# A change to a kernel

A Trainium2 kernel in raw Bass. Each change is traced through the code before it is run; then its result is given, and at the end why.

## The inputs

From the reference program:

~~~python
kernel_name = 'mk_xattn_ffn_d1_seqx_r8_11ee33'
~~~

The reference program's inputs, by name, type and shape:

~~~text
x: float32 [16, 64, 128]
ctx_1024: float32 [16, 64, 128]
L0_xattn_Wq: float32 [128, 128]
L0_xattn_bq: float32 [128]
L0_xattn_Wk: float32 [128, 128]
L0_xattn_bk: float32 [128]
L0_xattn_Wv: float32 [128, 128]
L0_xattn_bv: float32 [128]
L0_ffn_gate_w: float32 [8, 128]
L0_ffn_w1: float32 [8, 128, 128]
L0_ffn_b1: float32 [8, 128]
L0_ffn_w2: float32 [8, 128, 128]
L0_ffn_b2: float32 [8, 128]
L0_ffn_w3: float32 [8, 128, 128]
L0_ffn_b3: float32 [8, 128]
L0_ffn_sw1: float32 [256, 128]
L0_ffn_sw2: float32 [256, 128]
L0_ffn_sw3: float32 [128, 256]
~~~

## The kernel

This version passes the check below.

~~~python
from contextlib import ExitStack
import concourse.bass as bass
from concourse import mybir
F32 = mybir.dt.float32
F32R = mybir.dt.float32r
BF16 = mybir.dt.bfloat16
ALU = mybir.AluOpType
ACT = mybir.ActivationFunctionType
AX_X = mybir.AxisListType.X
P = 128
EPS = 1e-5
WARM_UP = 9
DMA = 16
PARTS, PART_ROWS = 3, 32
def xattn_moe_ffn_kernel(nc, x, ctx_t, project, value, routing, sw12_t, sw3_t, w13_t, w2_t, scores_dram, out_t):
    T = ctx_t.shape[1]
    NT = T // P
    G = 2
    HALF = T // G
    TH = NT // G
    S = 64
    E = w2_t.shape[0]
    C = sw3_t.shape[0]
    PAIRS = E // 2
    SCALE = 1.0 / float(P) ** 0.5
    assert P == 128 and HALF == 512 and C == 2 and E == 8
    with ExitStack() as ctx:
        def sb(name, shape, dt=F32):
            return ctx.enter_context(nc.sbuf_tensor(name, shape, dt))
        def sem(name):
            return ctx.enter_context(nc.semaphore(name))
        x_sb = sb("x_sb", [P, NT, P])
        ctx_sb = sb("ctx_sb", [P, T])
        project_sb = sb("project_sb", [P, 3 * P + 2])
        wk_sb, ident_sb, wq_sb = (project_sb[:, n * P:(n + 1) * P] for n in range(3))
        bk_sb, bq_sb = (project_sb[:, 3 * P + n:3 * P + n + 1] for n in range(2))
        value_sb = sb("value_sb", [P, 2 * P])
        wv_sb, bv_sb = value_sb[:, 0:P], value_sb[:, P:2 * P]
        routing_sb = sb("routing_sb", [P, P + 4 * E])
        b3_sb = routing_sb[:, 0:P]
        gate_sb = routing_sb[:, P:P + E]
        onehots_sb = routing_sb[:, P + E:P + 3 * E]
        rank_sb = routing_sb[:, P + 3 * E:P + 4 * E]
        sw12_sb = sb("sw12_sb", [P, 2 * C, P])
        sw3_sb = sb("sw3_sb", [P, C, P])
        ident_bf = sb("ident_bf", [P, P], BF16)
        stats = sb("stats", [P, 2, NT, 6])
        mean_var = sb("mean_var", [P, 2, NT, 2])
        var_eps = sb("var_eps", [P, 2, NT])
        rstd = sb("rstd", [P, 2, NT])
        minus_half = sb("minus_half", [P, NT])
        xn1 = sb("xn1", [P, NT, P])
        xn1_t = sb("xn1_t", [P, T])
        q_t, k_t = sb("q_t", [P, T]), sb("k_t", [P, T])
        v_sb = sb("v_sb", [P, NT, P])
        x_bv = sb("x_bv", [P, NT, P])
        score_max = sb("score_max", [P, NT])
        shifted = sb("shifted", [P, NT, S])
        probs = sb("probs", [P, NT, P])
        probs_t = sb("probs_t", [P, NT, P])
        prob_sum = sb("prob_sum", [P, NT])
        prob_rsum = sb("prob_rsum", [P, NT])
        x2 = sb("x2", [P, NT, P])
        xn2 = sb("xn2", [P, NT, P])
        x2_t = sb("x2_t", [P, T])
        xn2_t = sb("xn2_t", [P, T])
        small = {n: sb("route_" + n, [P, NT, E]) for n in (
            "shifted", "exp", "score", "eq", "key", "first", "rest", "second", "mask", "r1")}
        masked_by_expert = sb("masked_by_expert", [P, E, NT])
        small["masked"] = masked_by_expert[:, :, :].rearrange("p e t -> p t e")
        per_tile = {n: sb("route_" + n, [P, NT]) for n in (
            "lmax", "sum", "rsum", "key1", "max2", "key2")}
        route = sb("route", [P, NT, P], BF16)
        route_t = sb("route_t", [P, T], BF16)
        pick_score = sb("pick_score", [P, P], BF16)
        pick_b3 = sb("pick_b3", [P, E, P], BF16)
        b3_part = sb("b3_part", [P, P], BF16)
        b3_q1 = sb("b3_q1", [P, P], BF16)
        b3_r1 = sb("b3_r1", [P, P])
        b3_q2 = sb("b3_q2", [P, P], BF16)
        b3_r2 = sb("b3_r2", [P, P])
        warm = sb("warm", [P, HALF], BF16)
        table_load = sb("table_load", [P, 1])
        gate_act = sb("gate_act", [P, G * C, HALF])
        gated = sb("gated", [P, G * C, HALF])
        z_t = sb("z_t", [P, T])
        y_t = sb("y_t", [P, T])
        scores_t = sb("scores_t", [E * NT, P])
        score_rows = [sb(f"score_rows{p}", [P, T]) for p in range(2)]
        w13_raw = [sb(f"w13_raw{p}", [P, 2, P]) for p in range(2)]
        w13_hi = [sb(f"w13_hi{p}", [P, 2, P], F32R) for p in range(2)]
        w13_lo = [sb(f"w13_lo{p}", [P, 2, P], F32R) for p in range(2)]
        w2_sb = [sb(f"w2_sb{p}", [P, P + 2]) for p in range(2)]
        xs = [sb(f"xs{h}", [P, HALF]) for h in range(G)]
        xs_hi = [sb(f"xs_hi{h}", [P, HALF], F32R) for h in range(G)]
        xs_lo = [sb(f"xs_lo{h}", [P, HALF], F32R) for h in range(G)]
        hidden = [sb(f"hidden{h}", [P, HALF]) for h in range(G)]
        x3 = [sb(f"x3{h}", [P, HALF]) for h in range(G)]
        prod = [sb(f"prod{h}", [P, HALF]) for h in range(G)]
        bank = [ctx.enter_context(nc.psum_tensor(f"bank{i}", [P, 512], F32)) for i in range(8)]
        ps_k = ps_q = ps_x2t = ps_a1 = [bank[0], bank[1]]
        ps_v = ps_av = ps_a3 = [bank[2], bank[3]]
        ps_xn1t = ps_pt = ps_xn2t = ps_z = ps_a2 = [bank[4], bank[5]]
        ps_scores = ps_bcast = [bank[6], bank[7]]
        ps_logits = bank[7][:, 0:NT * E].rearrange("p (t e) -> p t e", e=E)
        ps_route_t = bank[7][:, :].bitcast(BF16)
        ps_scores_t = bank[2][0:E * NT, 0:P]
        ps_gate = lambda g, c: bank[g] if c == 0 else bank[6 + g]
        ps_up = lambda g, c: bank[2 + g] if c == 0 else bank[4 + g]
        ld = {n: sem("ld_" + n) for n in (
            "x0", "x1", "ctx0", "ctx1", "project", "value", "routing", "sw12", "sw3")}
        ld_w13 = [sem(f"ld_w13_{p}") for p in range(2)]
        ld_scores = [[sem(f"ld_scores_{p}_{h}") for h in range(G)] for p in range(2)]
        scores_stored = sem("scores_stored")
        ld_w2 = [sem(f"ld_w2_{p}") for p in range(2)]
        stored = sem("stored")
        y_last = [sem(f"y_last{h}") for h in range(G)]
        (kt_mm, v_mm, xn1t_mm, q_mm, scores_mm, pt_mm, av_mm, x2t_mm, xn2t_mm, logits_mm,
         gate_mm, up_mm, route_mm, bcast_mm, a1_mm, a3_mm, a2_mm) = (sem(n) for n in (
            "kt_mm", "v_mm", "xn1t_mm", "q_mm", "scores_mm", "pt_mm", "av_mm", "x2t_mm", "xn2t_mm", "logits_mm",
            "gate_mm", "up_mm", "route_mm", "bcast_mm", "a1_mm", "a3_mm", "a2_mm"))
        (kt_out, v_out, xn1t_out, q_out, exps, pt_out, x2t_out, xn2t_out, route_exp, silus,
         route_out, x3_out, xs_hi_out, w_hi_out, picks_score, ident_cast) = (sem(n) for n in (
            "kt_out", "v_out", "xn1t_out", "q_out", "exps", "pt_out", "x2t_out", "xn2t_out", "route_exp", "silus",
            "route_out", "x3_out", "xs_hi_out", "w_hi_out", "picks_score", "ident_cast"))
        (stat_dve, var_ready, xn1_ready, smax_ready, shift_ready, psum_ready, rsum_ready, x2_ready, xn2_ready,
         route_step, route_shift, route_rows, gated_ready, xs_out, xs_lo_out, prod_out) = (sem(n) for n in (
            "stat_dve", "var_ready", "xn1_ready", "smax_ready", "shift_ready", "psum_ready", "rsum_ready", "x2_ready",
            "xn2_ready", "route_step", "route_shift", "route_rows", "gated_ready", "xs_out", "xs_lo_out", "prod_out"))
        (warm_ready, table_loaded, masked_ready, scores_t_mm, scores_t_out, consts_ready, zeros_ready, var_eps_out, rstd_out, xbv_out, b3_step, pick_b3_ready, w_lo_out, y_out) = (
            sem(n) for n in (
                "warm_ready", "table_loaded", "masked_ready", "scores_t_mm", "scores_t_out", "consts_ready", "zeros_ready", "var_eps_out", "rstd_out", "xbv_out", "b3_step", "pick_b3_ready",
                "w_lo_out", "y_out"))
        tok = lambda g: slice(g * HALF, (g + 1) * HALF)
        tile = lambda t: slice(t * P, (t + 1) * P)
        tiles = lambda g: slice(g * TH, (g + 1) * TH)
        in_half = lambda t: slice((t % TH) * P, (t % TH + 1) * P)
        x_rows = x.rearrange("(t p) d -> p t d", p=P)
        block = ctx.enter_context(nc.Block())
        @block.sync
        def _(sp):
            sp.dma_start(x_sb[:, tiles(0), :], x_rows[:, tiles(0), :]).then_inc(ld["x0"], DMA)
            sp.dma_start(project_sb[:], project).then_inc(ld["project"], DMA)
            sp.dma_start(ctx_sb[:, tok(0)], ctx_t[:, tok(0)]).then_inc(ld["ctx0"], DMA)
            sp.dma_start(x_sb[:, tiles(1), :], x_rows[:, tiles(1), :]).then_inc(ld["x1"], DMA)
            sp.dma_start(value_sb[:], value).then_inc(ld["value"], DMA)
            sp.dma_start(ctx_sb[:, tok(1)], ctx_t[:, tok(1)]).then_inc(ld["ctx1"], DMA)
            sp.dma_start(routing_sb[:], routing).then_inc(ld["routing"], DMA)
            sp.dma_start(sw12_sb[:], sw12_t).then_inc(ld["sw12"], DMA)
            sp.dma_start(sw3_sb[:], sw3_t.rearrange("c h d -> h c d")).then_inc(ld["sw3"], DMA)
            for p in range(2):
                sp.dma_start(w13_raw[p][:], w13_t[p]).then_inc(ld_w13[p], DMA)
            sp.dma_start(w2_sb[0][:], w2_t[0]).then_inc(ld_w2[0], DMA)
            sp.wait_ge(scores_t_out, 1)
            sp.dma_start(scores_dram.rearrange("e (t p) -> (e t) p", p=P), scores_t[:]).then_inc(scores_stored, DMA)
            sp.wait_ge(scores_stored, DMA)
            def spread_scores(e, p, h):
                sp.dma_start(score_rows[p][:, tok(h)], scores_dram[e, tok(h)].to_broadcast([P, HALF])
                             ).then_inc(ld_scores[p][h], DMA)
            for h in range(G):
                spread_scores(slice(1, 2), 1, h)
            with sp.Fori(0, PAIRS - 1) as i:
                for p in range(2):
                    for h in range(G):
                        sp.wait_ge(xs_out, 4 * i + 2 * p + h + 1)
                        spread_scores(bass.ds(2 * i + p + 2, 1), p, h)
                    sp.wait_ge(w_lo_out, 2 * i + p + 1)
                    sp.dma_start(w13_raw[p][:], w13_t[bass.ds(2 * i + p + 2, 1)].rearrange("o d c h -> (o d) c h")
                                 ).then_inc(ld_w13[p], DMA)
                    sp.wait_ge(prod_out, G + 4 * i + 2 * p)
                    sp.dma_start(w2_sb[1 - p][:], w2_t[bass.ds(2 * i + p + 1, 1)].rearrange("o h d -> (o h) d")
                                 ).then_inc(ld_w2[1 - p], DMA)
            sp.wait_ge(prod_out, G + 2 * (E - 2))
            sp.dma_start(w2_sb[1][:], w2_t[E - 1]).then_inc(ld_w2[1], DMA)
            for h in range(G):
                sp.wait_ge(y_last[h], 1)
                sp.dma_start(out_t[:, tok(h)], y_t[:, tok(h)]).then_inc(stored, DMA)
            sp.wait_ge(stored, DMA * G)
        @block.gpsimd
        def _(pool):
            nc.gpsimd.memset(minus_half[:], -0.5).then_inc(consts_ready, 1)
            nc.gpsimd.memset(probs[:], 0.0).then_inc(zeros_ready, 1)
            nc.gpsimd.memset(route[:], 0.0).then_inc(zeros_ready, 1)
            def rsqrt_var(norm, g):
                pool.wait_ge(var_ready, G * norm + g + 1)
                nc.gpsimd.tensor_scalar(var_eps[:, norm, tiles(g)], mean_var[:, norm, tiles(g), 1], EPS, None,
                                        ALU.add).then_inc(var_eps_out, 1)
                pool.wait_ge(var_eps_out, G * norm + g + 1)
                pool.wait_ge(consts_ready, 1)
                nc.gpsimd.tensor_tensor(rstd[:, norm, tiles(g)], var_eps[:, norm, tiles(g)], minus_half[:, tiles(g)],
                                        ALU.pow).then_inc(rstd_out, 1)
            rsqrt_var(0, 0)
            rsqrt_var(0, 1)
            pool.wait_ge(ld["value"], DMA)
            for g in range(G):
                pool.wait_ge(ld[f"x{g}"], DMA)
                nc.gpsimd.tensor_tensor(x_bv[:, tiles(g), :], x_sb[:, tiles(g), :],
                                        bv_sb.unsqueeze(1).to_broadcast([P, TH, P]), ALU.add
                                        ).then_inc(xbv_out, 1)
            pool.wait_ge(ld["routing"], DMA)
            nc.gpsimd.tensor_copy(b3_q1[:], b3_sb).then_inc(b3_step, 1)
            pool.wait_ge(b3_step, 1)
            nc.gpsimd.tensor_tensor(b3_r1[:], b3_sb, b3_q1[:], ALU.subtract).then_inc(b3_step, 1)
            pool.wait_ge(b3_step, 2)
            nc.gpsimd.tensor_copy(b3_q2[:], b3_r1[:]).then_inc(b3_step, 1)
            pool.wait_ge(b3_step, 3)
            nc.gpsimd.tensor_tensor(b3_r2[:], b3_r1[:], b3_q2[:], ALU.subtract).then_inc(b3_step, 1)
            pool.wait_ge(b3_step, 4)
            nc.gpsimd.tensor_copy(b3_part[:], b3_r2[:]).then_inc(b3_step, 1)
            pool.wait_ge(b3_step, 5)
            nc.gpsimd.tensor_copy(b3_part[0:PART_ROWS, :], b3_q1[0:PART_ROWS, :]).then_inc(b3_step, 1)
            nc.gpsimd.tensor_copy(b3_part[PART_ROWS:2 * PART_ROWS, :], b3_q2[PART_ROWS:2 * PART_ROWS, :]
                                  ).then_inc(b3_step, 1)
            pool.wait_ge(b3_step, 7)
            nc.gpsimd.tensor_tensor(pick_b3[:], b3_part[:, :].unsqueeze(1).to_broadcast([P, E, P]),
                                    onehots_sb[:, E:2 * E].unsqueeze(2).to_broadcast([P, E, P]), ALU.mult
                                    ).then_inc(pick_b3_ready, 1)
            rsqrt_var(1, 0)
            rsqrt_var(1, 1)
            def split_low(e, p, i):
                pool.wait_ge(w_hi_out, e + 1)
                nc.gpsimd.tensor_tensor(w13_lo[p][:], w13_raw[p][:], w13_hi[p][:].bitcast(F32), ALU.subtract
                                        ).then_inc(w_lo_out, 1)
            split_low(0, 0, 0)
            for g in range(G):
                pool.wait_ge(prod_out, g + 1)
                pool.wait_ge(x2t_out, g + 1)
                nc.gpsimd.tensor_tensor(y_t[:, tok(g)], x2_t[:, tok(g)], z_t[:, tok(g)], ALU.add).then_inc(y_out, 1)
            def add_pair(i, last):
                for p in range(2):
                    for h in range(G):
                        s = 4 * i + 2 * p + h
                        if h == 0 and not (last and p == 1):
                            split_low(2 * i + p + 1, 1 - p, i)
                        if last and p == 1:
                            continue
                        pool.wait_ge(prod_out, G + s + 1)
                        pool.wait_ge(y_out, s + 1)
                        nc.gpsimd.tensor_tensor(y_t[:, tok(h)], y_t[:, tok(h)], prod[h][:], ALU.add
                                                ).then_inc(y_out, 1)
            with pool.Fori(0, PAIRS - 1) as i:
                add_pair(i, False)
            add_pair(PAIRS - 1, True)
        @block.scalar
        def _(act):
            act.wait_ge(ld["project"], DMA)
            nc.scalar.activation(ident_bf[:], ident_sb, ACT.Copy).then_inc(ident_cast, 1)
            def evac_k(g):
                act.wait_ge(kt_mm, g + 1)
                nc.scalar.activation(k_t[:, tok(g)], ps_k[g][:], ACT.Identity, bias=bk_sb
                                     ).then_inc(kt_out, 1)
            def evac_v(g):
                act.wait_ge(v_mm, g + 1)
                nc.scalar.activation(v_sb[:, tiles(g), :], ps_v[g][:].rearrange("p (t d) -> p t d", d=P), ACT.Copy
                                     ).then_inc(v_out, 1)
            def evac_xn1t(g):
                act.wait_ge(xn1t_mm, g + 1)
                nc.scalar.activation(xn1_t[:, tok(g)], ps_xn1t[g][:], ACT.Copy).then_inc(xn1t_out, 1)
            def evac_q(g):
                act.wait_ge(q_mm, g + 1)
                nc.scalar.activation(q_t[:, tok(g)], ps_q[g][:], ACT.Identity, bias=bq_sb
                                     ).then_inc(q_out, 1)
            def exp_scores(g):
                act.wait_ge(shift_ready, g + 1)
                for b in range(2):
                    rows = slice(b * S, (b + 1) * S)
                    nc.scalar.activation(probs[rows, tiles(g), rows], shifted[rows, tiles(g), :], ACT.Exp,
                                         scale=SCALE).then_inc(exps, 1)
            def evac_pt(g):
                act.wait_ge(pt_mm, g + 1)
                nc.scalar.activation(probs_t[:, tiles(g), :], ps_pt[g][:].rearrange("p (t d) -> p t d", d=P), ACT.Copy
                                     ).then_inc(pt_out, 1)
            def evac_xn2t(g):
                act.wait_ge(xn2t_mm, g + 1)
                nc.scalar.activation(xn2_t[:, tok(g)], ps_xn2t[g][:], ACT.Copy).then_inc(xn2t_out, 1)
            def evac_x2t(g):
                act.wait_ge(x2t_mm, g + 1)
                nc.scalar.activation(x2_t[:, tok(g)], ps_x2t[g][:], ACT.Copy).then_inc(x2t_out, 1)
            evac_k(0)
            evac_xn1t(0)
            evac_q(0)
            evac_k(1)
            evac_v(0)
            evac_xn1t(1)
            act.wait_ge(zeros_ready, 1)
            exp_scores(0)
            evac_q(1)
            evac_pt(0)
            evac_v(1)
            exp_scores(1)
            evac_pt(1)
            act.wait_ge(ld["routing"], DMA)
            nc.scalar.activation(pick_score[:], onehots_sb[:, 0:1].to_broadcast([P, P]), ACT.Copy
                                 ).then_inc(picks_score, 1)
            def shared_silu(g, c):
                act.wait_ge(gate_mm, C * g + c + 1)
                nc.scalar.activation(gate_act[:, C * g + c, :], ps_gate(g, c)[:], ACT.Silu).then_inc(silus, 1)
            evac_x2t(0)
            evac_xn2t(0)
            shared_silu(0, 0)
            evac_x2t(1)
            shared_silu(0, 1)
            evac_xn2t(1)
            nc.scalar.activation(table_load[:], ident_bf[:, 0:1], ACT.Exp).then_inc(table_loaded, 1)
            act.wait_ge(route_shift, 1)
            nc.scalar.activation(small["exp"][:], small["shifted"][:], ACT.Exp).then_inc(route_exp, 1)
            def split_high(e, p, loads):
                act.wait_ge(ld_w13[p], loads)
                nc.scalar.activation(w13_hi[p][:], w13_raw[p][:], ACT.Copy).then_inc(w_hi_out, 1)
            for c in range(C):
                shared_silu(1, c)
            split_high(0, 0, DMA)
            act.wait_ge(scores_t_mm, 1)
            nc.scalar.activation(scores_t[:], ps_scores_t, ACT.Copy).then_inc(scores_t_out, 1)
            act.wait_ge(route_mm, 1)
            for g in range(G):
                nc.scalar.activation(route_t[:, tok(g)], ps_route_t[:, tok(g)], ACT.Copy).then_inc(route_out, 1)
            def round_xs(s, h):
                act.wait_ge(xs_out, s + 1)
                nc.scalar.activation(xs_hi[h][:], xs[h][:], ACT.Copy).then_inc(xs_hi_out, 1)
            round_xs(0, 0)
            round_xs(1, 1)
            def expert_pair(i, last):
                for p in range(2):
                    e = 2 * i + p
                    for h in range(G):
                        s = 4 * i + 2 * p + h
                        if h == 0:
                            act.wait_ge(ld_w2[p], DMA * (i + 1))
                        act.wait_ge(a1_mm, s + 1)
                        act.wait_ge(a2_mm, s + 1)
                        nc.scalar.activation(hidden[h][:], ps_a1[h][:], ACT.Silu,
                                             bias=w2_sb[p][:, P:P + 1]).then_inc(silus, 1)
                        if h == 0 and not (last and p == 1):
                            split_high(e + 1, 1 - p, DMA * (i + 1 + p))
                        act.wait_ge(a3_mm, s + 1)
                        if not (last and p == 1):
                            round_xs(s + 2, h)
                        act.wait_ge(prod_out, s + 1)
                        nc.scalar.activation(x3[h][:], ps_a3[h][:], ACT.Copy).then_inc(x3_out, 1)
            with act.Fori(0, PAIRS - 1) as i:
                expert_pair(i, False)
            expert_pair(PAIRS - 1, True)
        @block.vector
        def _(dve):
            def stats_of(norm, t, src):
                nc.vector.bn_stats(stats[:, norm, t, :], src[:, t, :]).then_inc(stat_dve, 1)
            def aggregate(norm, t):
                dve.wait_ge(stat_dve, norm * NT + t + 1)
                ins = nc.vector.bn_aggr(mean_var[:, norm, t, :], stats[:, norm, t, :])
                if t % TH == TH - 1:
                    ins.then_inc(var_ready, 1)
            def normalise(norm, t, src, dst, ready):
                nc.vector.tensor_scalar(dst[:, t, :], src[:, t, :], mean_var[:, norm, t, 0:1],
                                        rstd[:, norm, t:t + 1], ALU.subtract, ALU.mult).then_inc(ready, 1)
            nc.vector.memset(warm[:], 0.0).then_inc(warm_ready, 1)
            for g in range(G):
                dve.wait_ge(ld[f"x{g}"], DMA)
                for t in range(g * TH, (g + 1) * TH):
                    stats_of(0, t, x_sb)
                for t in range(g * TH, (g + 1) * TH):
                    aggregate(0, t)
            for g in range(G):
                dve.wait_ge(rstd_out, g + 1)
                for t in range(g * TH, (g + 1) * TH):
                    normalise(0, t, x_sb, xn1, xn1_ready)
            def shift_scores(g):
                scores = ps_scores[g][:, 0:TH * S].rearrange("p (t k) -> p t k", k=S)
                dve.wait_ge(scores_mm, g + 1)
                nc.vector.reduce_max(score_max[:, tiles(g)], scores, AX_X).then_inc(smax_ready, 1)
                dve.wait_ge(smax_ready, g + 1)
                nc.vector.tensor_tensor(shifted[:, tiles(g), :], scores,
                                        score_max[:, tiles(g)].unsqueeze(2).to_broadcast([P, TH, S]),
                                        ALU.subtract).then_inc(shift_ready, 1)
            def sum_probs(g):
                for b in range(2):
                    rows = slice(b * S, (b + 1) * S)
                    dve.wait_ge(exps, 2 * g + b + 1)
                    nc.vector.reduce_sum(prob_sum[rows, tiles(g)], probs[rows, tiles(g), rows], AX_X
                                         ).then_inc(psum_ready, 1)
                dve.wait_ge(psum_ready, 2 * g + 2)
                nc.vector.reciprocal(prob_rsum[:, tiles(g)], prob_sum[:, tiles(g)]).then_inc(rsum_ready, 1)
            def x2_half(g):
                dve.wait_ge(rsum_ready, g + 1)
                dve.wait_ge(xbv_out, g + 1)
                dve.wait_ge(av_mm, g + 1)
                for t in range(g * TH, (g + 1) * TH):
                    nc.vector.scalar_tensor_tensor(out=x2[:, t, :], in0=ps_av[g][:, in_half(t)],
                                                   scalar=prob_rsum[:, t:t + 1], in1=x_bv[:, t, :],
                                                   op0=ALU.mult, op1=ALU.add).then_inc(x2_ready, 1)
                for t in range(g * TH, (g + 1) * TH):
                    dve.wait_ge(x2_ready, t + 1)
                    stats_of(1, t, x2)
                for t in range(g * TH, (g + 1) * TH):
                    aggregate(1, t)
            def xn2_half(g):
                dve.wait_ge(rstd_out, G + g + 1)
                for t in range(g * TH, (g + 1) * TH):
                    normalise(1, t, x2, xn2, xn2_ready)
            shift_scores(0)
            sum_probs(0)
            shift_scores(1)
            x2_half(0)
            sum_probs(1)
            xn2_half(0)
            x2_half(1)
            xn2_half(1)
            def shared_product(g, c):
                n = C * g + c
                dve.wait_ge(silus, n + 1)
                dve.wait_ge(up_mm, n + 1)
                nc.vector.tensor_tensor(gated[:, n, :], gate_act[:, n, :], ps_up(g, c)[:], ALU.mult
                                        ).then_inc(gated_ready, 1)
            steps = [0]
            def step(ins):
                steps[0] += 1
                ins.then_inc(route_step, 1)
                return steps[0]
            def after(n):
                dve.wait_ge(route_step, n)
            def over_experts(a):
                return a[:, :].unsqueeze(2).to_broadcast([P, NT, E])
            def first_of_equals(key, hot, eq_done, fill=()):
                after(eq_done)
                n = step(nc.vector.tensor_tensor(small["key"][:], small["eq"][:], ranks, ALU.mult))
                after(n)
                n = step(nc.vector.reduce_max(key[:], small["key"][:], AX_X))
                after(n)
                return step(nc.vector.tensor_tensor(hot[:], small["key"][:], over_experts(key), ALU.is_equal))
            shared_product(0, 0)
            shared_product(0, 1)
            ranks = rank_sb.unsqueeze(1).to_broadcast([P, NT, E])
            dve.wait_ge(ld["routing"], DMA)
            dve.wait_ge(logits_mm, NT)
            n = step(nc.vector.reduce_max(per_tile["lmax"][:], ps_logits, AX_X))
            after(n)
            nc.vector.tensor_tensor(small["shifted"][:], ps_logits, over_experts(per_tile["lmax"]), ALU.subtract
                                    ).then_inc(route_shift, 1)
            logits_read = step(nc.vector.tensor_tensor(small["eq"][:], ps_logits, over_experts(per_tile["lmax"]),
                                                       ALU.is_equal))
            first = first_of_equals(per_tile["key1"], small["first"], logits_read)
            dve.wait_ge(route_exp, 1)
            after(first)
            rest = step(nc.vector.scalar_tensor_tensor(out=small["rest"][:], in0=small["first"][:], scalar=-2.0,
                                                       in1=small["exp"][:], op0=ALU.mult, op1=ALU.add))
            total = step(nc.vector.reduce_sum(per_tile["sum"][:], small["exp"][:], AX_X))
            after(rest)
            top = step(nc.vector.reduce_max(per_tile["max2"][:], small["rest"][:], AX_X))
            after(total)
            inverse = step(nc.vector.reciprocal(per_tile["rsum"][:], per_tile["sum"][:]))
            after(top)
            equal = step(nc.vector.tensor_tensor(small["eq"][:], small["rest"][:], over_experts(per_tile["max2"]),
                                                 ALU.is_equal))
            after(inverse)
            step(nc.vector.tensor_tensor(small["score"][:], small["exp"][:], over_experts(per_tile["rsum"]), ALU.mult))
            second = first_of_equals(per_tile["key2"], small["second"], equal)
            after(second)
            n = step(nc.vector.tensor_tensor(small["mask"][:], small["first"][:], small["second"][:], ALU.add))
            after(n)
            dve.wait_ge(zeros_ready, 2)
            def part(p, c):
                return route[:, :, PART_ROWS * p + E * c:PART_ROWS * p + E * (c + 1)]
            nc.vector.tensor_tensor(small["masked"], small["score"][:], small["mask"][:], ALU.mult
                                    ).then_inc(masked_ready, 1)
            n = step(nc.vector.tensor_tensor(part(0, 0), small["score"][:], small["mask"][:], ALU.mult))
            after(n)
            dve.wait_ge(masked_ready, 1)
            step(nc.vector.tensor_tensor(small["r1"][:], small["masked"], part(0, 0), ALU.subtract))
            n = step(nc.vector.tensor_tensor(part(1, 0), small["masked"], part(0, 0), ALU.subtract))
            nc.vector.tensor_copy(route[:, :, :].rearrange("p t (q c) -> p t q c", c=PART_ROWS)[
                :, :, 0:PARTS, E:2 * E], small["mask"][:, :, :].unsqueeze(2).to_broadcast([P, NT, PARTS, E])
                ).then_inc(route_rows, 1)
            after(n)
            nc.vector.tensor_tensor(part(2, 0), small["r1"][:], part(1, 0), ALU.subtract).then_inc(route_rows, 1)
            def evac_z(g):
                dve.wait_ge(a2_mm, g + 1)
                nc.vector.tensor_copy(z_t[:, tok(g)], ps_z[g][:]).then_inc(prod_out, 1)
            def scale_tokens(h, scores):
                nc.vector.tensor_tensor(xs[h][:], xn2_t[:, tok(h)], scores, ALU.mult).then_inc(xs_out, 1)
            def scale_tokens_first(h):
                dve.wait_ge(bcast_mm, h + 1)
                scale_tokens(h, ps_bcast[h][:])
            def split_xs(s, h):
                dve.wait_ge(xs_hi_out, s + 1)
                nc.vector.tensor_tensor(xs_lo[h][:], xs[h][:], xs_hi[h][:].bitcast(F32), ALU.subtract
                                        ).then_inc(xs_lo_out, 1)
            shared_product(1, 0)
            shared_product(1, 1)
            dve.wait_ge(xn2t_out, G)
            scale_tokens_first(0)
            evac_z(0)
            split_xs(0, 0)
            scale_tokens_first(1)
            evac_z(1)
            split_xs(1, 1)
            dve.wait_ge(ld_scores[1][0], DMA)
            scale_tokens(0, score_rows[1][:, tok(0)])
            def expert_pair(i, last):
                for p in range(2):
                    for h in range(G):
                        s = 4 * i + 2 * p + h
                        if not (last and p == 1):
                            dve.wait_ge(a3_mm, s + 1)
                            split_xs(s + 2, h)
                        if h == 0 and not (last and p == 1):
                            dve.wait_ge(ld_scores[1 - p][1], DMA * (i + 1))
                            scale_tokens(1, score_rows[1 - p][:, tok(1)])
                        if h == 1 and not last:
                            dve.wait_ge(ld_scores[p][0], DMA * (i + 1 + p))
                            scale_tokens(0, score_rows[p][:, tok(0)])
                        if h == 0:
                            dve.wait_ge(ld_w2[p], DMA * (i + 1))
                        dve.wait_ge(a2_mm, G + s + 1)
                        dve.wait_ge(x3_out, s + 1)
                        dve.wait_ge(y_out, s + 1)
                        nc.vector.scalar_tensor_tensor(out=prod[h][:], in0=ps_a2[h][:],
                                                       scalar=w2_sb[p][:, P + 1:P + 2], in1=x3[h][:],
                                                       op0=ALU.add, op1=ALU.mult).then_inc(prod_out, 1)
                        if last and p == 1:
                            dve.wait_ge(prod_out, G + s + 1)
                            dve.wait_ge(y_out, G + s - 1)
                            nc.vector.tensor_tensor(y_t[:, tok(h)], y_t[:, tok(h)], prod[h][:], ALU.add
                                                    ).then_inc(y_last[h], 1)
            with dve.Fori(0, PAIRS - 1) as i:
                expert_pair(i, False)
            expert_pair(PAIRS - 1, True)
        @block.tensor
        def _(pe):
            def mm(out, lhs_t, rhs, start=True, stop=True):
                return nc.tensor.matmul(out, lhs_t, rhs, start=start, stop=stop)
            def keys(g):
                pe.wait_ge(ld["project"], DMA)
                pe.wait_ge(ld[f"ctx{g}"], DMA)
                mm(ps_k[g][:], wk_sb, ctx_sb[:, tok(g)]).then_inc(kt_mm, 1)
            def values(g, first, end):
                pe.wait_ge(ld["value"], DMA)
                pe.wait_ge(ld[f"ctx{g}"], DMA)
                for t in range(g * TH + first, g * TH + end):
                    last = mm(ps_v[g][:, in_half(t)], ctx_sb[:, tile(t)], wv_sb)
                if end == TH:
                    last.then_inc(v_mm, 1)
            def transposes(g, src, ready, dst, done):
                for t in range(g * TH, (g + 1) * TH):
                    pe.wait_ge(ready, t + 1)
                    last = nc.tensor.transpose(dst[g][:, in_half(t)], src[:, t, :], ident_sb)
                last.then_inc(done, 1)
            def queries(g):
                pe.wait_ge(xn1t_out, g + 1)
                pe.wait_ge(kt_out, g + 1)
                mm(ps_q[g][:], wq_sb, xn1_t[:, tok(g)]).then_inc(q_mm, 1)
            def scores(g):
                pe.wait_ge(q_out, g + 1)
                for t in range(g * TH, (g + 1) * TH):
                    for b in range(2):
                        seq = slice(t * P + b * S, t * P + (b + 1) * S)
                        last = mm(ps_scores[g][b * S:(b + 1) * S, (t % TH) * S:(t % TH + 1) * S],
                                  q_t[:, seq], k_t[:, seq])
                last.then_inc(scores_mm, 1)
            def turn_probs(g):
                pe.wait_ge(exps, 2 * g + 2)
                for t in range(g * TH, (g + 1) * TH):
                    last = nc.tensor.transpose(ps_pt[g][:, in_half(t)], probs[:, t, :], ident_sb)
                last.then_inc(pt_mm, 1)
            def attend(g):
                pe.wait_ge(pt_out, g + 1)
                pe.wait_ge(v_out, g + 1)
                for t in range(g * TH, (g + 1) * TH):
                    last = mm(ps_av[g][:, in_half(t)], probs_t[:, t, :], v_sb[:, t, :])
                last.then_inc(av_mm, 1)
            def logits(g):
                pe.wait_ge(xn2t_out, g + 1)
                if g == 0:
                    pe.wait_ge(ld["routing"], DMA)
                for t in range(g * TH, (g + 1) * TH):
                    mm(ps_logits[:, t, :], xn2_t[:, tile(t)], gate_sb).then_inc(logits_mm, 1)
            def shared_gate(g, c):
                mm(ps_gate(g, c)[:], sw12_sb[:, c, :], xn2_t[:, tok(g)]).then_inc(gate_mm, 1)
            def shared_up(g, c):
                mm(ps_up(g, c)[:], sw12_sb[:, C + c, :], xn2_t[:, tok(g)]).then_inc(up_mm, 1)
            def shared_down(g, c):
                pe.wait_ge(gated_ready, C * (g + 1))
                ins = mm(ps_z[g][:], sw3_sb[:, c, :], gated[:, C * g + c, :], start=(c == 0), stop=(c == C - 1))
                if c == C - 1:
                    ins.then_inc(a2_mm, 1)
            def broadcast_first(h):
                mm(ps_bcast[h][:], pick_score[:], route_t[:, tok(h)]).then_inc(bcast_mm, 1)
            def stay_warm(times, b):
                for _ in range(times):
                    mm(bank[b][:], warm[:, 0:P], warm[:])
            pe.wait_ge(warm_ready, 1)
            stay_warm(WARM_UP, 7)
            keys(0)
            transposes(0, xn1, xn1_ready, ps_xn1t, xn1t_mm)
            values(0, 0, TH - 1)
            queries(0)
            keys(1)
            scores(0)
            values(0, TH - 1, TH)
            transposes(1, xn1, xn1_ready, ps_xn1t, xn1t_mm)
            queries(1)
            turn_probs(0)
            values(1, 0, TH)
            scores(1)
            attend(0)
            turn_probs(1)
            attend(1)
            transposes(0, x2, x2_ready, ps_x2t, x2t_mm)
            transposes(0, xn2, xn2_ready, ps_xn2t, xn2t_mm)
            pe.wait_ge(shift_ready, G)
            stay_warm(4, 6)
            pe.wait_ge(xn2t_out, 1)
            pe.wait_ge(ld["sw12"], DMA)
            pe.wait_ge(x2t_out, 1)
            shared_gate(0, 0)
            shared_gate(0, 1)
            transposes(1, x2, x2_ready, ps_x2t, x2t_mm)
            shared_up(0, 0)
            logits(0)
            transposes(1, xn2, xn2_ready, ps_xn2t, xn2t_mm)
            shared_up(0, 1)
            logits(1)
            pe.wait_ge(x2t_out, 2)
            shared_gate(1, 0)
            pe.wait_ge(route_step, 2)
            shared_gate(1, 1)
            shared_up(1, 0)
            shared_up(1, 1)
            pe.wait_ge(ld["sw3"], DMA)
            shared_down(0, 0)
            pe.wait_ge(masked_ready, 1)
            nc.tensor.transpose(ps_scores_t, masked_by_expert[:, :, :].rearrange("p e t -> p (e t)"), ident_sb
                                ).then_inc(scores_t_mm, 1)
            shared_down(0, 1)
            pe.wait_ge(route_rows, 2)
            pe.wait_ge(ident_cast, 1)
            pe.wait_ge(silus, G * C)
            for t in range(NT):
                last = nc.tensor.transpose(ps_route_t[:, tile(t)], route[:, t, :], ident_bf[:])
            last.then_inc(route_mm, 1)
            pe.wait_ge(picks_score, 1)
            pe.wait_ge(route_out, 1)
            broadcast_first(0)
            pe.wait_ge(route_out, 2)
            broadcast_first(1)
            shared_down(1, 0)
            shared_down(1, 1)
            pe.wait_ge(pick_b3_ready, 1)
            def split_product(out, w, hi, lo, w_lo, stop):
                mm(out, w, hi, start=True, stop=False)
                mm(out, w, lo, start=False, stop=False)
                return mm(out, w_lo, hi, start=False, stop=stop)
            def up_product(s, h, p):
                pe.wait_ge(xs_lo_out, s + 1)
                split_product(ps_a1[h][:], w13_hi[p][:, 0, :], xs_hi[h][:], xs_lo[h][:], w13_lo[p][:, 0, :],
                              True).then_inc(a1_mm, 1)
            pe.wait_ge(w_lo_out, 1)
            up_product(0, 0, 0)
            def expert_pair(i, last):
                for p in range(2):
                    e = 2 * i + p
                    for h in range(G):
                        s = 4 * i + 2 * p + h
                        pe.wait_ge(silus, C * G + s)
                        split_product(ps_a3[h][:], w13_hi[p][:, 1, :], xs_hi[h][:], xs_lo[h][:], w13_lo[p][:, 1, :],
                                      False)
                        mm(ps_a3[h][:], pick_b3[:, bass.ds(e, 1), :].rearrange("p o d -> p (o d)"),
                           route_t[:, tok(h)], start=False, stop=True).then_inc(a3_mm, 1)
                        if h == 0:
                            up_product(s + 1, 1, p)
                        elif not (last and p == 1):
                            pe.wait_ge(w_lo_out, e + 2)
                            up_product(s + 1, 0, 1 - p)
                        if h == 0:
                            pe.wait_ge(ld_w2[p], DMA * (i + 1))
                        pe.wait_ge(silus, C * G + s + 1)
                        pe.wait_ge(prod_out, s + 1)
                        mm(ps_a2[h][:], w2_sb[p][:, 0:P], hidden[h][:]).then_inc(a2_mm, 1)
            with pe.Fori(0, PAIRS - 1) as i:
                expert_pair(i, False)
            expert_pair(PAIRS - 1, True)
def kernel(x, ctx_1024, L0_xattn_Wq, L0_xattn_bq, L0_xattn_Wk, L0_xattn_bk, L0_xattn_Wv, L0_xattn_bv,
           L0_ffn_gate_w, L0_ffn_w1, L0_ffn_b1, L0_ffn_w2, L0_ffn_b2, L0_ffn_w3, L0_ffn_b3,
           L0_ffn_sw1, L0_ffn_sw2, L0_ffn_sw3):
    import numpy as np
    import concourse.bacc as bacc
    from concourse import mybir as _mybir
    from concourse.bass_utils import run_bass_kernel_spmd as run
    a = np.asarray
    batch, seq, d = x.shape
    experts = L0_ffn_w1.shape[0]
    chunks = L0_ffn_sw1.shape[0] // P
    b3_rows = np.zeros((P, d), a(L0_ffn_b3).dtype)
    for p in range(PARTS):
        b3_rows[PART_ROWS * p + experts:PART_ROWS * p + 2 * experts] = a(L0_ffn_b3)
    sw12 = np.concatenate([a(L0_ffn_sw1).reshape(chunks, P, d), a(L0_ffn_sw2).reshape(chunks, P, d)])
    onehots = np.zeros((P, 2 * experts), np.float32)
    for p in range(PARTS):
        for c in range(2 * experts):
            onehots[PART_ROWS * p + c, c] = 1.0
    arrays = {
        "x": a(x).reshape(batch * seq, d),
        "ctx_t": a(ctx_1024).reshape(batch * seq, d).T,
        "project": np.concatenate([a(L0_xattn_Wk), np.eye(P, dtype=np.float32), a(L0_xattn_Wq),
                                   a(L0_xattn_bk)[:, None], a(L0_xattn_bq)[:, None]], axis=1),
        "value": np.concatenate([a(L0_xattn_Wv), np.broadcast_to(a(L0_xattn_bv), (P, d))], axis=1),
        "routing": np.concatenate([b3_rows, a(L0_ffn_gate_w).T, onehots,
                                   np.broadcast_to(np.arange(experts, 0, -1, dtype=np.float32), (P, experts))],
                                  axis=1),
        "sw12_t": sw12.transpose(2, 0, 1),
        "sw3_t": a(L0_ffn_sw3).T.reshape(chunks, P, d),
        "w13_t": np.stack([a(L0_ffn_w1).transpose(0, 2, 1), a(L0_ffn_w3).transpose(0, 2, 1)], axis=2),
        "w2_t": np.concatenate([a(L0_ffn_w2).transpose(0, 2, 1), a(L0_ffn_b1)[:, :, None], a(L0_ffn_b2)[:, :, None]],
                               axis=2),
    }
    nc = bacc.Bacc("TRN2", target_bir_lowering=False, num_devices=1)
    feeds, args = {}, []
    for name, value in arrays.items():
        value = np.ascontiguousarray(value)
        feeds[f"in_{name}"] = value
        args.append(nc.dram_tensor(f"in_{name}", value.shape, _mybir.dt.from_np(value.dtype),
                                   kind="ExternalInput").ap())
    args.append(nc.dram_tensor("scores_dram", (experts, batch * seq), _mybir.dt.float32, kind="Internal").ap())
    args.append(nc.dram_tensor("out_t", (d, batch * seq), _mybir.dt.float32, kind="ExternalOutput").ap())
    xattn_moe_ffn_kernel(nc, *args)
    r = run(nc, [feeds], core_ids=[0])
    return np.ascontiguousarray(r.results[0]["out_t"].T).reshape(batch, seq, d)
~~~

## The check

Each version is built for the chip and then run in the instruction-level simulator with its race detector on. The run must end, and the outputs must be finite and agree with the reference within bounds. A version can fail by a data race, a semaphore race, a deadlock, NaN or inf, wrong values, a read of memory that it has not written, or a refusal by the build. The simulator fills memory that was never written with NaN and refuses most reads of bytes that still belong to an earlier tile. The race detector takes semaphore waits and drains, with what follows from them, as order. Queue order serves between TensorE's matmuls and transposes, except in the row-tile case below; on another engine it does not order a compute instruction's write after an earlier compute instruction's read, whatever the distance. It also counts as data races, when nothing orders them, two engines on one PSUM bank and 32-partition quadrant, reads included; two matmuls from different row tiles of one tiling mode into one bank and quadrant; and two Pool instructions in which different Q7 cores both read or both write the same 16 partitions, the cores being counted from each operand's start partition. A wait on an engine's compute instruction covers its earlier compute instructions. Most reads of SBUF or PSUM bytes last written under another tensor's name are refused, padding included.

## Change 1, to the kernel above

~~~diff
--- before.py
+++ after.py
@@ -140,9 +140,9 @@
         @block.sync
         def _(sp):
             sp.dma_start(x_sb[:, tiles(0), :], x_rows[:, tiles(0), :]).then_inc(ld["x0"], DMA)
+            sp.dma_start(x_sb[:, tiles(1), :], x_rows[:, tiles(1), :]).then_inc(ld["x1"], DMA)
             sp.dma_start(project_sb[:], project).then_inc(ld["project"], DMA)
             sp.dma_start(ctx_sb[:, tok(0)], ctx_t[:, tok(0)]).then_inc(ld["ctx0"], DMA)
-            sp.dma_start(x_sb[:, tiles(1), :], x_rows[:, tiles(1), :]).then_inc(ld["x1"], DMA)
             sp.dma_start(value_sb[:], value).then_inc(ld["value"], DMA)
             sp.dma_start(ctx_sb[:, tok(1)], ctx_t[:, tok(1)]).then_inc(ld["ctx1"], DMA)
             sp.dma_start(routing_sb[:], routing).then_inc(ld["routing"], DMA)
@@ -217,23 +217,24 @@
                                     ).then_inc(pick_b3_ready, 1)
             rsqrt_var(1, 0)
             rsqrt_var(1, 1)
-            def split_low(e, p, i):
+            def split_low(e, p):
                 pool.wait_ge(w_hi_out, e + 1)
                 nc.gpsimd.tensor_tensor(w13_lo[p][:], w13_raw[p][:], w13_hi[p][:].bitcast(F32), ALU.subtract
                                         ).then_inc(w_lo_out, 1)
-            split_low(0, 0, 0)
+            split_low(0, 0)
             for g in range(G):
                 pool.wait_ge(prod_out, g + 1)
                 pool.wait_ge(x2t_out, g + 1)
                 nc.gpsimd.tensor_tensor(y_t[:, tok(g)], x2_t[:, tok(g)], z_t[:, tok(g)], ALU.add).then_inc(y_out, 1)
+            split_low(1, 1)
             def add_pair(i, last):
                 for p in range(2):
                     for h in range(G):
                         s = 4 * i + 2 * p + h
-                        if h == 0 and not (last and p == 1):
-                            split_low(2 * i + p + 1, 1 - p, i)
                         if last and p == 1:
                             continue
+                        if h == 1 and not last:
+                            split_low(2 * i + p + 2, p)
                         pool.wait_ge(prod_out, G + s + 1)
                         pool.wait_ge(y_out, s + 1)
                         nc.gpsimd.tensor_tensor(y_t[:, tok(h)], y_t[:, tok(h)], prod[h][:], ALU.add
@@ -279,12 +280,12 @@
             evac_k(0)
             evac_xn1t(0)
             evac_q(0)
+            evac_xn1t(1)
             evac_k(1)
-            evac_v(0)
-            evac_xn1t(1)
             act.wait_ge(zeros_ready, 1)
             exp_scores(0)
             evac_q(1)
+            evac_v(0)
             evac_pt(0)
             evac_v(1)
             exp_scores(1)
@@ -488,12 +489,13 @@
             shared_product(1, 1)
             dve.wait_ge(xn2t_out, G)
             scale_tokens_first(0)
+            scale_tokens_first(1)
+            split_xs(0, 0)
             evac_z(0)
-            split_xs(0, 0)
-            scale_tokens_first(1)
+            split_xs(1, 1)
             evac_z(1)
-            split_xs(1, 1)
             dve.wait_ge(ld_scores[1][0], DMA)
+            dve.wait_ge(xs_lo_out, 1)
             scale_tokens(0, score_rows[1][:, tok(0)])
             def expert_pair(i, last):
                 for p in range(2):
@@ -502,6 +504,7 @@
                         if not (last and p == 1):
                             dve.wait_ge(a3_mm, s + 1)
                             split_xs(s + 2, h)
+                        dve.wait_ge(xs_lo_out, s + 2)
                         if h == 0 and not (last and p == 1):
                             dve.wait_ge(ld_scores[1 - p][1], DMA * (i + 1))
                             scale_tokens(1, score_rows[1 - p][:, tok(1)])
@@ -593,13 +596,13 @@
             transposes(0, xn1, xn1_ready, ps_xn1t, xn1t_mm)
             values(0, 0, TH - 1)
             queries(0)
+            transposes(1, xn1, xn1_ready, ps_xn1t, xn1t_mm)
             keys(1)
             scores(0)
             values(0, TH - 1, TH)
-            transposes(1, xn1, xn1_ready, ps_xn1t, xn1t_mm)
             queries(1)
+            values(1, 0, TH)
             turn_probs(0)
-            values(1, 0, TH)
             scores(1)
             attend(0)
             turn_probs(1)
@@ -637,22 +640,22 @@
             for t in range(NT):
                 last = nc.tensor.transpose(ps_route_t[:, tile(t)], route[:, t, :], ident_bf[:])
             last.then_inc(route_mm, 1)
+            shared_down(1, 0)
             pe.wait_ge(picks_score, 1)
             pe.wait_ge(route_out, 1)
             broadcast_first(0)
             pe.wait_ge(route_out, 2)
             broadcast_first(1)
-            shared_down(1, 0)
             shared_down(1, 1)
             pe.wait_ge(pick_b3_ready, 1)
-            def split_product(out, w, hi, lo, w_lo, stop):
-                mm(out, w, hi, start=True, stop=False)
-                mm(out, w, lo, start=False, stop=False)
-                return mm(out, w_lo, hi, start=False, stop=stop)
+            def split_product(s, h, out, w_hi, w_lo, stop):
+                pe.wait_ge(xs_hi_out, s + 1)
+                mm(out, w_hi, xs_hi[h][:], start=True, stop=False)
+                mm(out, w_lo, xs_hi[h][:], start=False, stop=False)
+                pe.wait_ge(xs_lo_out, s + 1)
+                return mm(out, w_hi, xs_lo[h][:], start=False, stop=stop)
             def up_product(s, h, p):
-                pe.wait_ge(xs_lo_out, s + 1)
-                split_product(ps_a1[h][:], w13_hi[p][:, 0, :], xs_hi[h][:], xs_lo[h][:], w13_lo[p][:, 0, :],
-                              True).then_inc(a1_mm, 1)
+                split_product(s, h, ps_a1[h][:], w13_hi[p][:, 0, :], w13_lo[p][:, 0, :], True).then_inc(a1_mm, 1)
             pe.wait_ge(w_lo_out, 1)
             up_product(0, 0, 0)
             def expert_pair(i, last):
@@ -661,8 +664,7 @@
                     for h in range(G):
                         s = 4 * i + 2 * p + h
                         pe.wait_ge(silus, C * G + s)
-                        split_product(ps_a3[h][:], w13_hi[p][:, 1, :], xs_hi[h][:], xs_lo[h][:], w13_lo[p][:, 1, :],
-                                      False)
+                        split_product(s, h, ps_a3[h][:], w13_hi[p][:, 1, :], w13_lo[p][:, 1, :], False)
                         mm(ps_a3[h][:], pick_b3[:, bass.ds(e, 1), :].rearrange("p o d -> p (o d)"),
                            route_t[:, tok(h)], start=False, stop=True).then_inc(a3_mm, 1)
                         if h == 0:
~~~

### Trace

1. Hunks, in the diff's order.
 - SP: the `x1` load moves ahead of `project`; semaphore `ld["x1"]`.
 - Pool: `split_low` drops an argument; `split_low(1, 1)` follows the two first `y_t` adds; in the loop `split_low(2 * i + p + 2, p)` runs at h == 1. Touches `w13_lo`, `w13_raw`, `w13_hi`, `w_hi_out`, `w_lo_out`.
 - ACT: `evac_xn1t(1)` comes before `evac_k(1)`, and `evac_v(0)` after `evac_q(1)`.
 - DVE prelude: `scale_tokens_first(1)`, `split_xs` and `evac_z` are reordered; a new wait `xs_lo_out` ≥ 1.
 - DVE loop: a new wait `xs_lo_out` ≥ s + 2.
 - PE start: `transposes(1, xn1…)` and `values(1, 0, TH)` move earlier; banks 1 to 7.
 - PE middle: `shared_down(1, 0)` moves before the broadcasts; banks 5, 6, 7.
 - PE experts: `split_product` takes s and h, waits on `xs_hi_out`, and waits on `xs_lo_out` only before its third matmul.

2. SP. Each moved load has its own semaphore and its own destination, so `dve.wait_ge(ld[f"x{g}"], DMA)` and the others still mean what they meant. Nothing follows from this hunk.

3. Pool, counts. `split_low` runs for expert 0, expert 1, then in the Fori for 2i+p+2: i=0 gives 2 and 3, i=1 gives 4 and 5, i=2 gives 6 and 7. `w_lo_out` ends at 8. PE's largest wait, `pe.wait_ge(w_lo_out, e + 2)` at e=6, is 8. The counts agree.

4. Pool, overwriting. Does `split_low(2, 0)` overwrite `w13_lo[0]` while PE still uses expert 0? It waits `w_hi_out` ≥ 3. ACT raises that in `split_high(2, 0)` at s=2, after `act.wait_ge(a1_mm, s + 1)` = 3. PE issues the a1 group of s=2 after the a3 group of s=1, and the Trainium skill's TensorE page states that matmuls start and complete in program order. Expert 0's reads are therefore done. Overwriting `w13_hi[0]` also needs Pool's read of it to be done: `ld_w13[0]` = 32 comes from a load behind `sp.wait_ge(w_lo_out, 1)`. Both are ordered.

5. Pool, cycle? At s=1 Pool holds back its add until `w_hi_out` ≥ 3, with `y_out` = 3. ACT at s=2 needs `a1_mm` ≥ 3 and `a2_mm` ≥ 3. PE's a1 group for s=2 needs `w_lo_out` ≥ 2, which `split_low(1, 1)` gave, and the third a2 increment (expert step 0) needs `prod_out` ≥ 1 and `silus` ≥ 5. DVE's product at s=1 needs `y_out` ≥ 2, and at s=2 needs 3. None needs Pool's held add. At a general odd s, `y_out` = s+2 while Pool waits, and DVE's steps s and s+1 need s+1 and s+2. At the end, `y_out` reaches 16 after s=13, and `y_last` at s=15 needs G + 15 − 1 = 16. No cycle here.

6. ACT and PE start. PE runs transposes(1) to bank 5, then keys(1) to bank 1; ACT empties them in that order. `queries(1)` waits `xn1t_out` ≥ 2 and `kt_out` ≥ 2, so bank 1 is free. `scores(0)` needs only `q_out` ≥ 1, so ACT's `exp_scores(0)` can be met before `evac_v(0)`. `turn_probs(0)` into bank 4 follows `xn1t_out` ≥ 1; `turn_probs(1)` into bank 5 follows 2. `attend(0)` overwrites bank 2 only after `pe.wait_ge(v_out, g + 1)`, and `attend(1)` bank 3 after `v_out` ≥ 2. `values(1, 0, TH)` is the first use of bank 3. The hunk closes.

7. PE middle. `shared_down(1, 0)` opens a group in bank 5, which `shared_product(1, 1)` reads. `pe.wait_ge(gated_ready, C * (g + 1))` = 4 covers that read. The broadcasts write banks 6 and 7, so the open group's written bits in bank 5 are untouched. DVE reaches `gated_ready` 4 without needing a broadcast. Closed.

8. DVE prelude. Now `scale_tokens_first(1)` precedes `split_xs(0, 0)`, so `xs_hi_out` ≥ 2 no longer covers that split. Does the third scale overwrite `xs[0]` under the read? `dve.wait_ge(xs_lo_out, 1)` orders it, and ACT's read is covered by `xs_hi_out` ≥ 1. Bank 4 and 5 evacuations still wait `a2_mm` 1 and 2. Closed.

9. PE split. The first two matmuls need `xs_hi` and both weight halves only: `xs_hi_out` ≥ s+1 and the earlier `w_lo_out` wait. At a3 of step s, bank 2+h was read by the x3 copy of s−2; `silus` ≥ 4+s is ACT's later hidden of s−1, so the copy is covered. The a1 bank of step s+1 was read by hidden s−1, same wait. `round_xs(s + 2, h)` overwrites `xs_hi[h]` after `a3_mm` ≥ s+1, whose third product followed `xs_lo_out` ≥ s+1. Ordered.

10. DVE loop wait. `dve.wait_ge(xs_lo_out, s + 2)` stands at the level of the `if`s, outside `if not (last and p == 1):`, so it runs for all 16 values of s. Is each value reached? `xs_lo_out` rises only in `split_xs`: 2 in the prelude, then `split_xs(s + 2, h)` at each s with not (last and p == 1).
 - s=0: 3 splits issued, wait 2; met. It orders `scale_tokens(1, …)` behind the split of step 1.
 - s=7: 10 issued, wait 9; met.
 - s=13 (i=3, p=0, h=1): 16 issued, wait 15; met.
 - s=14 (last, p=1): no split, still 16; wait 16; met.
 - s=15 (last, p=1, h=1): no split, still 16; wait 17.

11. Can anything else supply the seventeenth increment? The prelude has `split_xs(0, 0)` and `split_xs(1, 1)`; the Fori covers i=0..2 (s=0..11, 12 splits) and the final pair s=12, 13 (2 splits). 2+12+2 = 16. No other line increments `xs_lo_out`. DVE stops at s=15 before its product, so `y_last[1]` never rises, and `sp.wait_ge(y_last[h], 1)` for h=1 holds SP for ever.

12. Weighing. The orders traced in steps 4 to 9 are all closed by waits, so no race comes before the last step. The wait for 17 against a total of 16 does not depend on timing and stops DVE on every schedule. The forecast is a hang at the end of the last expert.

Verdict before the run: it deadlocks (chance of passing: 2 in 100).

### Result

The version deadlocked.

~~~text
DeadlockException: Deadlock detected!
simulate(): machine quiescent with 5 timeline(s) still parked — deadlock:
  The program has branches, so an instruction said to be still to come may never run.
  Core 0: DVE is stuck at I-702 (EventSemaphore, just before kernel.py:519): xs_lo_out (Sem168) is 16 and must be >= 17. Everything found on this core that adds to it has run; DVE I-685 (TensorTensor, kernel.py:486) is the last in program order.
  Core 0: SP is stuck at I-147 (DMACopy, kernel.py:177): y_last1 (Sem120) is 0 and must be >= 1. DVE I-707 (TensorTensor, kernel.py:525) would add 1, but comes 4 instructions after I-702, where DVE is stuck.
  Core 0: ACT is stuck at I-1074 (EventSemaphore, just after kernel.py:341): barrier_Pool_Activation_PE_DVE_SP_release (Sem97) is 0 and must be >= 1. PL I-1083 (EventSemaphore) would add 4, but comes 1 instruction after I-1082, where PL is stuck.
  Core 0: PL is stuck at I-1082 (EventSemaphore, just after kernel.py:240): barrier_Pool_Activation_PE_DVE_SP_gather (Sem96) is 2 and must be >= 4. SP I-1079 (Drain, just after kernel.py:177) would add 1, but comes 2 instructions after I-147, where SP is stuck; 1 more instruction would add to it.
  Core 0: PE is stuck at I-1076 (EventSemaphore, just after kernel.py:533): barrier_Pool_Activation_PE_DVE_SP_release (Sem97) is 0 and must be >= 1. PL I-1083 (EventSemaphore) would add 4, but comes 1 instruction after I-1082, where PL is stuck.
~~~

## Trying a fix

Steps 10 and 11 found it: DVE's I-702 is `dve.wait_ge(xs_lo_out, s + 2)` at s=15, where Sem168 stands at 16 and must reach 17. SP's `y_last1` and the three barrier lines only follow. The wait belongs under the guard of `split_xs(s + 2, h)`, since no `scale_tokens` runs outside it.

~~~diff
--- before.py
+++ after.py
@@ -505,5 +505,5 @@
                             dve.wait_ge(a3_mm, s + 1)
                             split_xs(s + 2, h)
-                        dve.wait_ge(xs_lo_out, s + 2)
+                            dve.wait_ge(xs_lo_out, s + 2)
                         if h == 0 and not (last and p == 1):
                             dve.wait_ge(ld_scores[1 - p][1], DMA * (i + 1))
~~~

The guarded wait now runs for s=0 to 13 and asks for at most 15 of the 16 increments. Every `scale_tokens` in the loop still stands behind it, so the earlier split's read of `xs[h]` stays ordered. Steps 14 and 15 write no `xs`. The remaining risk is a race or wrong value that the deadlock hid; the moved waits and bank reuses traced in steps 4 to 9 appear closed. Chance of passing: 93 in 100.

The patched version passed the check.

The pass confirms that the guarded wait ends the deadlock and that the deadlock hid no second fault that the check can see; the patched version was not run on a chip. The patch cures the fault and gives up no part of the change. The guard still leaves a wait at s=13, where `scale_tokens` does not run. Placing the wait in the two branches that call `scale_tokens` would be narrower.

## Why change 1 failed

A wait hangs on every schedule when its threshold exceeds everything the program can add. That rule is arithmetic on the code's own lines. A chip would hang too: the Trainium skill's page on debugging hangs names unsatisfiable semaphore waits as a cause.

Before the change, the loop's scales were protected through ACT. `split_xs(s + 2, h)` waits `xs_hi_out` ≥ s+3, which `round_xs` raises after `xs_out` ≥ s+3. The scale behind that count follows the split of step s+1 on DVE, so that split's read is done. This chain survives the change, so in the loop the new wait adds no order that `scale_tokens` lacked. The wait that step 8 names, before the loop, is the one that closes a gap.

The trace in hindsight. The forecast was right, and steps 10 and 11 decided it.

The patched version keeps every other line of the change, so its pass supports steps 2 to 9 under the checker, the new load, ACT and PE orders included. No run tested any of these hunks alone.

To carry over. When a wait is added to a loop whose increments are skipped in the last trips, count the total increments and compare it with the threshold at the final trip. Check whether the wait sits inside the same guard as the access it protects.
